# A change to a kernel

A Trainium2 kernel in Tile. Each change is traced through the code before it is run; then its result is given, and at the end why.

## The inputs

The reference program's inputs, by name, type and shape:

~~~text
x: float32 [32, 128, 128]
ctx_1024: float32 [32, 77, 128]
mask_1x1xSxS2_ik0: int32 [1, 1, 128, 77]
L0_xattn_W_q: float32 [128, 128]
L0_xattn_b_q: float32 [128]
L0_xattn_W_k: float32 [128, 128]
L0_xattn_b_k: float32 [128]
L0_xattn_W_v: float32 [128, 128]
L0_xattn_b_v: float32 [128]
L0_xattn_W_o: float32 [128, 128]
L0_xattn_b_o: float32 [128]
L0_ffn_Wp: float32 [128, 128]
L0_ffn_sim_matrix: float32 [8, 128]
L0_ffn_temperature: float32 []
L0_ffn_W1: float32 [8, 128, 512]
L0_ffn_b1: float32 [8, 512]
L0_ffn_W2: float32 [8, 512, 128]
L0_ffn_b2: float32 [8, 128]
~~~

## The kernel

This version passes the check below. Parts that the changes do not touch are left out, as marked.

~~~python
import math
from contextlib import ExitStack
import concourse.bass as bass
import concourse.tile as tile
from concourse import mybir
from concourse.masks import make_identity
from concourse._compat import with_exitstack
F32 = mybir.dt.float32
I32 = mybir.dt.int32
U32 = mybir.dt.uint32
BF16 = mybir.dt.bfloat16
AF = mybir.ActivationFunctionType
ALU = mybir.AluOpType
AX = mybir.AxisListType
PSUM = bass.MemoryType.PSUM
P = 128
NB = 32
S = 128
SK = 77
D = 128
H = 16
DK = D // H
G = 4
J = H // G
E = 8
F = 512
FC = F // P
BB = 4
NBLK = NB // BB
TB = BB * S
W = 256
WH = W // P
LIST = NB * S
NT = (2 * NB * S + E * (W - 1)) // W
EARLY = 5
NT1 = -(-(2 * EARLY * TB - E * (W - 1)) // W)
NT2 = NT - NT1
ROW = D + 1
NPART = 3 * H
SCALE = 1.0 / math.sqrt(DK)
WCOLS = F + FC * D + FC + D
AHEAD = 3
ZR = 8
FAR = 1 << 20
EPS_LN = 1e-5
EPS_L2SQ = 1e-24
NEG = -3e38
@with_exitstack
def kernel_body(
    ctx: ExitStack,
    tc: tile.TileContext,
    x: bass.AP,
# ... lines 53 to 70 left out
):
    nc = tc.nc
    cpool = ctx.enter_context(tc.tile_pool(name="const", bufs=1))
    keep = ctx.enter_context(tc.tile_pool(name="keep", bufs=1))
    ctx.enter_context(tc.manual_schedule())
    def const_load(shape, src, name, eng):
        t = cpool.tile(shape, F32, name=name)
        eng.dma_start(out=t, in_=src)
        return t
    wkT = const_load([D, D], wkT_d, "wkT", nc.scalar)
    wqT = const_load([D, D], wqT_d, "wqT", nc.scalar)
    bk = const_load([D, 1], bk_d, "bk", nc.scalar)
    mask_sb = cpool.tile([S, SK], I32, name="mask_sb")
# ... lines 84 to 86 left out
    def load_block():
        i = len(x2)
        x2.append(keep.tile([S, BB, D], F32, name=f"x2_{i}"))
        nc.sync.dma_start(
            out=x2[i], in_=x[i * BB : (i + 1) * BB].rearrange("b s d -> s b d")
        )
        ctxT.append(cpool.tile([D, BB * SK], F32, name=f"ctxT{i}"))
        nc.sync.dma_start(out=ctxT[i], in_=ctxT_d[:, i * BB * SK : (i + 1) * BB * SK])
# ... lines 95 to 97 left out
    idle = cpool.tile([P, 512], BF16, name="idle")
    nc.vector.memset(idle, 0.0)
    ident = cpool.tile([P, P], F32, name="ident")
    make_identity(nc, ident)
    neghalf = cpool.tile([P, NB], F32, name="neghalf")
    nc.gpsimd.memset(neghalf, -0.5)
    ones_bf = cpool.tile([P, P], BF16, name="ones_bf")
    nc.gpsimd.memset(ones_bf, 1.0)
    before = cpool.tile([P, P], BF16, name="before")
    nc.gpsimd.affine_select(
        before, ones_bf, pattern=[[1, P]], compare_op=ALU.is_gt, fill=0.0,
        base=0, channel_multiplier=-1,
    )
    sel = cpool.tile([P, H, SK], BF16, name="sel")
# ... lines 112 to 116 left out
    seen = cpool.tile([S, SK], F32, name="seen")
    nc.vector.memset(seen, NEG)
    zeros = cpool.tile([S, SK], F32, name="zeros")
    nc.vector.memset(zeros, 0.0)
    ones_k = cpool.tile([SK, SK], F32, name="ones_k")
    nc.vector.memset(ones_k, 1.0)
    wo = cpool.tile([P, 2, D], F32, name="wo")
    nc.gpsimd.memset(wo, 0.0)
    warm = cpool.tile([P, 1], F32, name="warm")
    nc.scalar.activation(warm, wo[:, 0, 0:1], AF.Sqrt)
    eps_ln = cpool.tile([P, 1], F32, name="eps_ln")
    nc.vector.memset(eps_ln, EPS_LN)
    ident_bf = cpool.tile([P, P], BF16, name="ident_bf")
    nc.vector.tensor_copy(ident_bf, ident)
    headmask = cpool.tile([P, J], F32, name="headmask")
# ... lines 132 to 137 left out
    lower = cpool.tile([P, 1], F32, name="lower")
# ... lines 139 to 144 left out
    upper = cpool.tile([P, 1], F32, name="upper")
    nc.vector.tensor_scalar(upper, lower, -1.0, 1.0, op0=ALU.mult, op1=ALU.add)
    hsel = cpool.tile([NPART, H], F32, name="hsel")
# ... lines 148 to 150 left out
    bqs = cpool.tile([D, 1], F32, name="bqs")
    def iota(shape, pattern, name, base=0, channel=0):
        t = cpool.tile(shape, F32, name=name)
        nc.gpsimd.iota(
            t, pattern=pattern, base=base, channel_multiplier=channel,
            allow_small_or_imprecise_dtypes=True,
        )
        return t
    vblks = []
    def clear_values():
        v = cpool.tile([SK, BB, H, 4 * DK], F32, name=f"vblk{len(vblks)}")
        nc.gpsimd.memset(v, 0.0)
        fields = v.rearrange("k b (a c h) e -> k b a c h e", a=2, h=2)
        for a in range(2):
            for h in range(2):
                at0 = 2 * DK * h + DK * (1 - a)
                nc.gpsimd.memset(fields[:, :, a, :, h, at0 : at0 + DK], 1.0)
        vblks.append(v)
    top = keep.tile([P, NB, 2], F32, name="top")
    nsq = keep.tile([P, NB], F32, name="nsq")
    run = keep.tile([P, E], F32, name="run")
    lists = nc.dram_tensor("lists", (E * LIST, ROW), F32, kind="Internal").ap()
    wall = nc.dram_tensor("wall", (E, P, WCOLS), F32, kind="Internal").ap()
    both = nc.dram_tensor("both", (2 * NB * S, D), F32, kind="Internal").ap()
    def unordered(ins, group):
        tc.declare_no_dep(ins.ins, group=group, reason="rows differ")
        tc.add_to_no_dep_group(group, ins.ins)
    def beyond(ins):
        tc.declare_no_dep(ins.ins, group="first tiles", reason="slots behind theirs")
        tc.add_to_no_dep_group("later slots", ins.ins)
    def behind(ins, product):
        if product is not None:
            tc.add_manual_dep(
                ins.ins, product.ins.name,
                mybir.DependencyInfo(
                    mybir.DependencyClass.Sync, mybir.DependencyReason.SCHED_ONLY
                ),
                reason="in step with TensorE",
            )
    def inverse_root(pool, out, v, tag):
        n = v.shape[-1]
        nc.gpsimd.tensor_tensor(out, v, neghalf[:, :n], ALU.pow)
        t = pool.tile([P, n], F32, tag=tag, name=tag)
        nc.gpsimd.tensor_tensor(t, out, out, ALU.mult)
        nc.gpsimd.tensor_tensor(t, t, v, ALU.mult)
        nc.gpsimd.tensor_scalar(t, t, -0.5, 1.5, op0=ALU.mult, op1=ALU.add)
        nc.gpsimd.tensor_tensor(out, out, t, ALU.mult)
    att = ExitStack()
    a1 = ctx.enter_context(tc.tile_pool(name="att1", bufs=1))
    p2 = ctx.enter_context(tc.tile_pool(name="att2", bufs=2))
    p3 = ctx.enter_context(tc.tile_pool(name="att3", bufs=3))
    psum = att.enter_context(tc.tile_pool(name="psum", bufs=1, space=PSUM))
    psA01 = psum.tile([P, 2, 512], F32, name="psA01")
    psA2 = psum.tile([P, 512], F32, name="psA2")
    psA3 = psum.tile([P, 512], F32, name="psA3")
    psB01 = psum.tile([P, 2, 512], F32, name="psB01")
    psB2 = psum.tile([P, 512], F32, name="psB2")
    psB3 = psum.tile([P, 512], F32, name="psB3")
    psA = [psA01[:, 0, :], psA01[:, 1, :], psA2, psA3]
    psB = [psB01[:, 0, :], psB01[:, 1, :], psB2, psB3]
    zrow = cpool.tile([P, ZR * ROW], F32, name="zrow")
    def clear(n):
        nc.sync.dma_start(
            out=lists[n * P * ZR : (n + 1) * P * ZR, :].rearrange("(p n) c -> p (n c)", n=ZR),
            in_=zrow,
        )
    made = {}
    def load_output():
        made["woT"] = const_load([D, D], woT_d, "woT", nc.sync)
        with nc.allow_non_contiguous_dma(reason="one column"):
            made["bv"] = const_load([D, 1], bv_d.rearrange("a d -> d a"), "bv", nc.sync)
        made["bo"] = const_load([P, D], bo_d.to_broadcast([P, D]), "bo", nc.sync)
        for n in range(H):
            a, m = divmod(n, H // 2)
            nc.sync.dma_start(
                out=wo[2 * DK * m + DK * a : 2 * DK * m + DK * (a + 1), a, :],
                in_=woT_d[n * DK : (n + 1) * DK, :],
            )
    def load_gate():
        made["wpT"] = const_load([D, D], wpT_d, "wpT", nc.sync)
        made["sim"] = const_load([E, D], sim_d, "sim", nc.sync)
        made["temp"] = const_load([P, 1], temp_d.to_broadcast([P, 1]), "temp", nc.sync)
        made["b2T"] = const_load([D, E], b2T_d, "b2T", nc.sync)
    def output_bias(bank):
        bvs = a1.tile([D, P], F32, name="bvs")
        nc.vector.tensor_copy(bvs, made["bv"].to_broadcast([D, P]))
        nc.tensor.matmul(bank[:, :D], bvs, made["woT"], start=True, stop=True)
        made["bias"] = a1.tile([P, D], F32, name="bias")
        nc.vector.tensor_tensor(made["bias"], bank[:, :D], made["bo"], ALU.add)
    def add_bias(i):
        nc.gpsimd.tensor_tensor(
            x2[i], x2[i], made["bias"].unsqueeze(1).to_broadcast([P, BB, D]), ALU.add
        )
    def expert_bias(bank):
        nc.tensor.transpose(bank[:E, :D], made["b2T"], ident)
        made["b2"] = a1.tile([E, D], F32, name="b2")
        nc.vector.tensor_copy(made["b2"], bank[:E, :D])
    def lay_out(e):
        if e < E:
# ... lines 250 to 253 left out
            )
            return
        with nc.allow_non_contiguous_dma(reason="a few bytes a partition, once"):
            nc.sync.dma_start(
                out=wall[:, :, F + FC * D : F + FC * D + FC].rearrange("e p c -> p e c"),
# ... lines 259 to 264 left out
    def similarity_norms():
        sq = a1.tile([E, D], F32, name="simsq")
        nc.vector.tensor_tensor(sq, made["sim"], made["sim"], ALU.mult)
        sn = a1.tile([P, 1], F32, name="simnorm")
        nc.vector.memset(sn, 1.0)
        nc.vector.tensor_reduce(sn[:E], sq, AX.X, ALU.add)
        nc.vector.tensor_scalar(sn[:E], sn[:E], EPS_L2SQ, None, op0=ALU.max)
        rn = a1.tile([P, 1], F32, name="simroot")
        inverse_root(a1, rn, sn, "simroot_t")
        made["rn"] = rn
    def similarities():
        made["simn"] = a1.tile([E, D], F32, name="simn")
        rtemp = a1.tile([P, 1], F32, name="rtemp")
        nc.vector.reciprocal(rtemp, made["temp"])
        nc.vector.tensor_scalar(
            made["simn"], made["sim"], made["rn"][:E], rtemp[:E], op0=ALU.mult, op1=ALU.mult
        )
    def turn_gate(bank):
        nc.tensor.transpose(bank[:, :E], made["simn"], ident[:E, :E])
        nc.tensor.transpose(bank[:, E : E + D], made["wpT"], ident)
        made["simT"] = a1.tile([D, E], F32, name="simT")
        nc.vector.tensor_copy(made["simT"], bank[:, :E])
        made["wp"] = a1.tile([D, D], F32, name="wp")
        nc.vector.tensor_copy(made["wp"], bank[:, E : E + D])
    def join_gate(bank):
        wps = made["wps"] = a1.tile([D, D + E], F32, name="wps")
        nc.vector.tensor_copy(wps[:, :D], made["wpT"])
        nc.tensor.matmul(bank[:, :E], made["wp"], made["simT"], start=True, stop=True)
        nc.vector.tensor_copy(wps[:, D:], bank[:, :E])
    mvs, inv, shift = {}, {}, {}
    def mv_of(k):
        if k not in mvs:
            mvs[k] = p2.tile([S, 2, BB, 2], F32, tag="mv", name="mv")
        return mvs[k]
    def stats(mv, src):
        st = p3.tile([S, nc.vector.BN_STATS_DIM], F32, tag="st", name="st")
        nc.vector.bn_stats(st, src)
        nc.vector.bn_aggr(mv, st)
    def stats1(i, b):
        stats(mv_of(i - 3)[:, 1, b, :], x2[i][:, b, :])
    def roots(k):
        lo, hi = (0 if k >= 0 else BB), (2 * BB if k + 3 < NBLK else BB)
        mv = mvs[k].rearrange("s a b c -> s (a b) c")
        ve = p2.tile([P, 2 * BB], F32, tag="ve", name="ve")
        rs = p2.tile([P, 2 * BB], F32, tag="rs", name="rs")
        sh = p2.tile([P, 2 * BB], F32, tag="sh", name="sh")
        cols = slice(lo, hi)
        nc.gpsimd.tensor_scalar(ve[:, cols], mv[:, cols, 1], EPS_LN, None, op0=ALU.add)
        inverse_root(p2, rs[:, cols], ve[:, cols], "rs_t")
        nc.gpsimd.tensor_tensor(sh[:, cols], mv[:, cols, 0], rs[:, cols], ALU.mult)
        nc.gpsimd.tensor_scalar(sh[:, cols], sh[:, cols], -1.0, None, op0=ALU.mult)
        inv[k], shift[k] = rs, sh
    def normed(dst, i, b, k, second):
        c = b + (0 if second else BB)
        nc.scalar.activation(
            dst, x2[i][:, b, :], AF.Identity,
            bias=shift[k][:, c : c + 1], scale=inv[k][:, c : c + 1],
        )
    xns, xnTs, qs, ks, kblks = {}, {}, {}, {}, {}
    def norm1(i):
        xns[i] = p2.tile([S, BB, D], F32, tag="xn", name="xn")
        for b in range(BB):
            normed(xns[i][:, b, :], i, b, i - 3, False)
    def turn1(i, bank):
        for b in range(BB):
            nc.tensor.transpose(bank[:, b * S : (b + 1) * S], xns[i][:, b, :], ident)
        xnTs[i] = p2.tile([D, TB], F32, tag="xnT", name="xnT")
        nc.scalar.copy(xnTs[i], bank)
    def project_q(i, bank):
        nc.tensor.matmul(bank, wqT, xnTs[i], start=True, stop=True)
        qs[i] = p2.tile([D, TB], F32, tag="q", name="q")
        nc.scalar.activation(qs[i], bank, AF.Identity, bias=bqs, scale=SCALE)
    def project_k(i, bank):
        nc.tensor.matmul(bank[:, : BB * SK], wkT, ctxT[i], start=True, stop=True)
        ks[i] = p2.tile([D, BB, SK], F32, tag="k", name="k")
        nc.scalar.activation(
            ks[i].rearrange("d b k -> d (b k)"), bank[:, : BB * SK], AF.Identity, bias=bk
        )
    def spread_k(i):
        kblks[i] = p2.tile([D, BB, J, SK], F32, tag="kblk", name="kblk")
        for j in range(J):
            nc.scalar.activation(
                kblks[i][:, :, j, :], ks[i], AF.Copy, scale=headmask[:, j : j + 1]
            )
    def project_v(i, bank):
        for b in range(BB):
            nc.tensor.matmul(
                bank[:SK, b * D : (b + 1) * D], ctxT[i][:, b * SK : (b + 1) * SK], wvT,
                start=True, stop=True,
            )
        src = bank[:SK].rearrange("k (b a c h d) -> k b a c h d", b=BB, a=2, h=2, d=DK)
        dst = vblks[i % 2].rearrange("k b (a c h) e -> k b a c h e", a=2, h=2)
        for a in range(2):
            for h in range(2):
# ... lines 359 to 361 left out
                )
    mxs, parts, pTs, cTs, sums, quotients, scores, turned = ({} for _ in range(8))
    def maxima(t):
        i, b = divmod(t, BB)
        for g in range(G):
            nc.tensor.matmul(
                psA[g][:, : J * SK], ident_bf, maskq.rearrange("s j k -> s (j k)"),
                start=True, stop=False,
            )
        for g in range(G):
            rows = slice(32 * g, 32 * g + 32)
            scores[t] = nc.tensor.matmul(
                psA[g][:, : J * SK],
                qs[i][rows, b * S : (b + 1) * S],
                kblks[i][rows, b].rearrange("d j k -> d (j k)"),
                start=False, stop=True,
            )
        mxs[t] = p3.tile([S, H], F32, tag="mx", name="mx")
# ... lines 380 to 390 left out
    def split(t):
        p = p3.tile([S, 3, H], BF16, tag="parts", name="parts")
        r = p3.tile([S, H], F32, tag="rest", name="rest_m")
        nc.gpsimd.tensor_copy(p[:, 0, :], mxs[t])
        nc.gpsimd.tensor_tensor(r, mxs[t], p[:, 0, :], ALU.subtract)
        nc.gpsimd.tensor_copy(p[:, 1, :], r)
        nc.gpsimd.tensor_tensor(p[:, 2, :], r, p[:, 1, :], ALU.subtract)
        parts[t] = p
    def turn_parts(t):
        turned[t] = nc.tensor.matmul(
            psA[3][:NPART, :S], parts[t].rearrange("s n h -> s (n h)"), ident_bf,
            start=True, stop=True,
        )
        nc.scalar.copy(adds[t % 3][:NPART], psA[3][:NPART, :S])
    def exponentials(t):
        i, b = divmod(t, BB)
        for j in range(J):
            for g in range(G):
                rows = slice(32 * g, 32 * g + 32)
                nc.tensor.matmul(
                    psB[g][:SK, j * S : (j + 1) * S],
                    kblks[i][rows, b, j, :],
                    qs[i][rows, b * S : (b + 1) * S],
                    start=(j == 0), stop=False,
                )
        for g in range(G):
            for j in range(J):
                nc.tensor.matmul(
                    psB[g][:SK, j * S : (j + 1) * S], sel[: NPART + SK, g * J + j, :],
                    adds[t % 3], start=False, stop=(j == J - 1),
                )
        pTs[t] = p2.tile([SK, H, S], F32, tag="pT", name="pT")
        nc.scalar.activation(
            pTs[t][:, : 2 * J, :].rearrange("k (g j) s -> k g (j s)", g=2),
            psB01[:SK], AF.Exp,
        )
        for g in (2, 3):
            nc.scalar.activation(
                pTs[t][:, g * J : (g + 1) * J, :].rearrange("k j s -> k (j s)"),
                psB[g][:SK], AF.Exp,
            )
    def context(t):
        i, b = divmod(t, BB)
        pc = psB[0][:, : 2 * S].rearrange("p (a s) -> p a s", a=2)
        for a in range(2):
            for h in range(2):
                for c in range(4):
                    n = a * (H // 2) + 2 * c + h
                    sums[t] = nc.tensor.matmul(
                        pc[32 * c : 32 * c + 32, a, :], vblks[i % 2][:, b, n, :],
                        pTs[t][:, n, :], start=(h == 0), stop=(h == 1),
                    )
        cs = p2.tile([P, 2, S], F32, tag="cs", name="cs")
        nc.scalar.copy(cs, pc)
        dn = p2.tile([P, S], F32, tag="dn", name="dn")
        nc.scalar.activation(dn, pc[:, 0, :], AF.Copy, scale=upper)
        nc.vector.scalar_tensor_tensor(
            dn, cs[:, 1, :], lower, dn, op0=ALU.mult, op1=ALU.add
        )
        nc.vector.reciprocal(dn, dn)
        quotients[t] = cs, dn
    def divide(t):
        cs, dn = quotients[t]
        rd = p2.tile([P, S], F32, tag="rd", name="rd")
        nc.vector.stream_shuffle(rd, dn, [p ^ DK for p in range(32)])
        cTs[t] = p2.tile([P, 2, S], F32, tag="cT", name="cT")
        nc.vector.tensor_tensor(
            cTs[t], cs, rd.unsqueeze(1).to_broadcast([P, 2, S]), ALU.mult
        )
    def output(t):
        i, b = divmod(t, BB)
        po = psA[1][:, :D]
        for a in range(2):
            nc.tensor.matmul(
                po, cTs[t][:, a, :], wo[:, a, :], start=(a == 0), stop=(a == 1)
            )
        nc.vector.tensor_tensor(x2[i][:, b, :], po, x2[i][:, b, :], ALU.add)
        stats(mv_of(i)[:, 0, b, :], x2[i][:, b, :])
    rows, xn2Ts, gates, hots, picks, places, slots = ({} for _ in range(7))
    def norm2(k):
        rows[k] = p2.tile([P, 2, BB, ROW], F32, tag="rows", name="rows")
        nc.gpsimd.iota(
            rows[k][:, :, :, D : D + 1].bitcast(I32),
            pattern=[[1, 2], [2 * S, BB], [0, 1]],
            base=2 * S * BB * k, channel_multiplier=2,
        )
        for b in range(BB):
            normed(rows[k][:, 0, b, :D], k, b, k, True)
        nc.scalar.copy(rows[k][:, 1, :, :D], rows[k][:, 0, :, :D])
    def turn2(k, bank):
        for b in range(BB):
            nc.tensor.transpose(bank[:, b * S : (b + 1) * S], rows[k][:, 0, b, :D], ident)
        xn2Ts[k] = p2.tile([D, TB], F32, tag="xn2T", name="xn2T")
        nc.scalar.copy(xn2Ts[k], bank)
    def project_gate(k, h, bank):
        if h == 0:
            gates[k] = p2.tile([P, BB, E], F32, tag="gate", name="gate")
        pp = bank[:, : 2 * (D + E)].rearrange("s (b e) -> s b e", b=2)
        for b in range(2):
            c = 2 * h + b
            nc.tensor.matmul(
                pp[:, b, :], xn2Ts[k][:, c * S : (c + 1) * S], made["wps"], start=True, stop=True
            )
        for b in range(2):
            junk = p2.tile([S, D], F32, tag="junk", name="junk")
# ... lines 496 to 501 left out
    def choose(k, h):
        gate = gates[k]
        if h == 0:
            bests[k] = p2.tile([P, BB, E], F32, tag="best", name="best")
            ats[k] = p2.tile([P, BB, E], U32, tag="at", name="at")
        for b in (2 * h, 2 * h + 1):
            nc.vector.max(bests[k][:, b, :], gate[:, b, :])
            nc.vector.max_index(ats[k][:, b, :], bests[k][:, b, :], gate[:, b, :])
    def mark(k):
        nc.vector.tensor_copy(top[:, k * BB : (k + 1) * BB, :], bests[k][:, :, 0:2])
        atf = p2.tile([P, BB, 2], F32, tag="atf", name="atf")
        nc.vector.tensor_copy(atf, ats[k][:, :, 0:2])
        hot = p2.tile([P, BB, 2, E], F32, tag="hot", name="hot")
# ... lines 515 to 520 left out
        pick = p2.tile([P, BB, E], BF16, tag="pick", name="pick")
        nc.vector.tensor_tensor(pick, hot[:, :, 0, :], hot[:, :, 1, :], ALU.max)
        hots[k], picks[k] = hot, pick
    def scale_chosen():
        nc.gpsimd.tensor_scalar(nsq, nsq, EPS_L2SQ, None, op0=ALU.max)
        rn = keep.tile([P, NB], F32, name="rn")
        inverse_root(keep, rn, nsq, "rn_t")
        nc.gpsimd.tensor_tensor(
            top, top, rn.unsqueeze(2).to_broadcast([P, NB, 2]), ALU.mult
        )
    def count(k, bank):
        pick = picks[k]
        before_ps, all_ps = bank[:, : BB * E], bank[:, 256 : 256 + E]
        nc.tensor.matmul(
            before_ps, before, pick.rearrange("p b e -> p (b e)"), start=True, stop=False
        )
        for b in range(BB - 1):
            nc.tensor.matmul(
                before_ps[:, (b + 1) * E :].rearrange("p (n e) -> p n e", e=E),
                ones_bf,
                pick[:, b : b + 1, :].to_broadcast([P, BB - 1 - b, E]),
                start=False, stop=(b == BB - 2),
            )
        for b in range(BB):
            nc.tensor.matmul(
                all_ps, ones_bf, pick[:, b, :], start=(b == 0), stop=(b == BB - 1)
            )
        places[k] = p2.tile([P, BB, E], F32, tag="place", name="place")
        nc.vector.tensor_tensor(
            places[k],
            before_ps.rearrange("p (b e) -> p b e", e=E),
            run.unsqueeze(1).to_broadcast([P, BB, E]),
            ALU.add,
        )
        nc.vector.tensor_tensor(run, all_ps, run, ALU.add)
    def slot_of(k):
        hot = hots[k]
        for n in range(2):
            nc.gpsimd.tensor_tensor(hot[:, :, n, :], hot[:, :, n, :], places[k], ALU.mult)
        slotf = p2.tile([P, BB, 2], F32, tag="slotf", name="slotf")
        nc.vector.tensor_reduce(
            slotf.rearrange("p b k -> p (b k)"),
            hot.rearrange("p b k e -> p (b k) e"), AX.X, ALU.add,
        )
        slots[k] = p2.tile([P, BB, 2], U32, tag="slot", name="slot")
        nc.vector.tensor_scalar(slots[k], slotf, float(FAR), None, op0=ALU.add)
    def send(k, lo, hi, after=None):
        for n in range(lo, hi):
            b, c = divmod(n, 2)
            ins = nc.gpsimd.indirect_dma_start(
                out=lists,
                out_offset=bass.IndirectOffsetOnAxis(ap=slots[k][:, b, c : c + 1], axis=0),
                in_=rows[k][:, c, b, :],
                in_offset=None,
                bounds_check=E * LIST - 1,
                oob_is_err=False,
            )
            unordered(ins, "lists")
# ... lines 579 to 582 left out
    def keep_going(n):
        for _ in range(n):
            nc.tensor.matmul(psA[3], idle[:, :P], idle, start=True, stop=True)
    def roots_of(i):
        mv = mvs[i - 3].rearrange("s a b c -> s (a b) c")[:, BB:]
        ve = a1.tile([P, BB], F32, name=f"first_ve{i}")
        rs = a1.tile([P, 2 * BB], F32, name=f"first_rs{i}")
        sh = a1.tile([P, 2 * BB], F32, name=f"first_sh{i}")
        nt = a1.tile([P, BB], F32, name=f"first_nt{i}")
        r = rs[:, BB:]
        nc.scalar.activation(r, mv[:, :, 1], AF.Sqrt, bias=eps_ln)
        def rest():
            nc.vector.tensor_scalar(ve, mv[:, :, 1], EPS_LN, None, op0=ALU.add)
            nc.vector.reciprocal(r, r)
            nc.vector.tensor_tensor(nt, r, r, ALU.mult)
            nc.vector.tensor_tensor(nt, nt, ve, ALU.mult)
            nc.vector.tensor_scalar(nt, nt, -0.5, 1.5, op0=ALU.mult, op1=ALU.add)
            nc.vector.tensor_tensor(r, r, nt, ALU.mult)
            nc.vector.scalar_tensor_tensor(
                sh[:, BB:], mv[:, :, 0], -1.0, r, op0=ALU.mult, op1=ALU.mult
            )
            inv[i - 3], shift[i - 3] = rs, sh
        return rest
    clear_values()
    keep_going(7)
    project_k(0, psB[2])
    for b in range(BB):
        stats1(0, b)
    first = roots_of(0)
    spread_k(0)
    nc.vector.copy_predicated(seen, mask_sb, zeros)
    first()
    xns[0] = p2.tile([S, BB, D], F32, tag="xn", name="xn")
    for b in range(BB):
        nc.vector.tensor_scalar(
            xns[0][:, b, :], x2[0][:, b, :],
            inv[-3][:, BB + b : BB + b + 1], shift[-3][:, BB + b : BB + b + 1],
            op0=ALU.mult, op1=ALU.add,
        )
    keep_going(6)
    nc.tensor.transpose(psA[0][:SK, :S], seen, ident)
    keep_going(2)
    for b in range(BB):
        nc.tensor.transpose(psB[0][:, b * S : (b + 1) * S], xns[0][:, b, :], ident)
    xnTs[0] = p2.tile([D, TB], F32, tag="xnT", name="xnT")
    nc.vector.tensor_copy(xnTs[0], psB[0])
    nc.vector.tensor_scalar(bqs, bq, SCALE, None, op0=ALU.mult)
    keep_going(2)
    project_q(0, psB[1])
    for b in range(BB):
        stats1(1, b)
    second = roots_of(1)
    nc.scalar.activation(warm, warm, AF.Exp)
    maskq = cpool.tile([S, J, SK], BF16, name="maskq")
    nc.vector.tensor_copy(maskq, seen.unsqueeze(1).to_broadcast([S, J, SK]))
    seenT = a1.tile([SK, S], F32, name="seenT")
    nc.vector.tensor_copy(seenT, psA[0][:SK, :S])
    vis = a1.tile([SK, S], F32, name="vis")
    nc.vector.tensor_scalar(vis, seenT, -1.0, None, op0=ALU.is_ge)
    nc.tensor.matmul(psA[1][:SK, :S], ones_k, vis, start=True, stop=True)
    keep_going(2)
    nc.vector.reciprocal(vis, psA[1][:SK, :S])
    second()
    maskT = a1.tile([SK, S], BF16, name="maskT")
# ... lines 647 to 649 left out
    nc.vector.tensor_scalar(
        sel[:NPART], hsel.unsqueeze(2).to_broadcast([NPART, H, SK]), -1.0, None,
        op0=ALU.mult,
    )
    load_block()
    load_output()
    load_gate()
    adds = []
    for n in range(3):
        m = a1.tile([NPART + SK, S], BF16, name=f"adds{n}")
        nc.sync.dma_start(out=m[NPART:], in_=maskT)
        adds.append(m)
    tb = ctx.enter_context(tc.tile_pool(name="tab", bufs=1))
    taken = tb.tile([P, E], F32, name="taken")
    upto = tb.tile([P, E, E], F32, name="upto")
    where, voids = [], []
    def set_up():
        made["iota_e"] = iota([P, E], [[1, E]], "iota_e")
        made["iota_t"] = iota([P, NT2], [[1, NT2]], "iota_t")
        made["iota_w"] = iota([P, WH], [[P, WH]], "iota_w", channel=1)
        made["begin"] = iota([P, E], [[LIST, E]], "begin", base=-FAR)
        nc.vector.tensor_copy(run, made["begin"])
        nc.vector.tensor_tensor(
            upto,
            made["iota_e"].unsqueeze(1).to_broadcast([P, E, E]),
            made["iota_e"].unsqueeze(2).to_broadcast([P, E, E]),
            ALU.is_le,
        )
    def table(name, nt, rest):
        def new(shape, what, dtype=F32):
            return tb.tile(shape, dtype, name=what + name)
        def by_tile(t):
            return t.unsqueeze(2).to_broadcast([P, nt, E])
        def by_expert(t):
            return t.unsqueeze(1).to_broadcast([P, nt, E])
        count = new([P, E], "count")
        nc.vector.tensor_tensor(count, run, made["begin"], ALU.subtract)
        yield
        whole_i = new([P, E], "whole_i", I32)
        nc.vector.tensor_scalar(
            whole_i, count, float(W - 1 if rest else 0), None, op0=ALU.add
        )
        yield
        nc.vector.tensor_scalar(
            whole_i, whole_i, int(math.log2(W)), None, op0=ALU.arith_shift_right
        )
        yield
        tiles = new([P, E], "tiles")
        nc.vector.tensor_copy(tiles, whole_i)
        yield
        if rest:
            nc.vector.tensor_tensor(tiles, tiles, taken, ALU.subtract)
            yield
        to = new([P, E, E], "to")
        nc.vector.tensor_tensor(
            to, upto, tiles.unsqueeze(1).to_broadcast([P, E, E]), ALU.mult
        )
        yield
        cum = new([P, E], "cum")
        nc.vector.tensor_reduce(cum, to, AX.X, ALU.add)
        yield
        past = new([P, nt, E], "past")
        nc.vector.tensor_tensor(
            past, by_expert(cum), by_tile(made["iota_t"][:, :nt]), ALU.is_le
        )
        yield
        of = new([P, nt], "of")
        nc.vector.tensor_reduce(of, past, AX.X, ALU.add)
        yield
        nc.vector.tensor_tensor(past, past, by_expert(tiles), ALU.mult)
        yield
        skip = new([P, nt], "skip")
        nc.vector.tensor_reduce(skip, past, AX.X, ALU.add)
        yield
        nc.vector.tensor_tensor(skip, made["iota_t"][:, :nt], skip, ALU.subtract)
        yield
        w = new([P, nt, 2], "where", I32)
        if rest:
            own = new([P, nt, E], "own")
            nc.vector.tensor_tensor(own, by_expert(made["iota_e"]), by_tile(of), ALU.is_equal)
            yield
            has = new([P, nt, E], "has")
            nc.vector.tensor_tensor(has, own, by_expert(count), ALU.mult)
            yield
            left = new([P, nt], "left")
            nc.vector.tensor_reduce(left, has, AX.X, ALU.add)
            yield
            nc.vector.tensor_tensor(own, own, by_expert(taken), ALU.mult)
            yield
            before_it = new([P, nt], "before_it")
            nc.vector.tensor_reduce(before_it, own, AX.X, ALU.add)
            yield
            nc.vector.tensor_tensor(skip, skip, before_it, ALU.add)
            yield
            nc.vector.scalar_tensor_tensor(
                skip, of, float(E), skip, op0=ALU.is_lt, op1=ALU.mult
            )
            yield
            nc.vector.tensor_scalar(of, of, float(E - 1), None, op0=ALU.min)
            yield
            nc.vector.scalar_tensor_tensor(
                left, skip, -float(W), left, op0=ALU.mult, op1=ALU.add
            )
            yield
        else:
            nc.vector.tensor_tensor(taken, cum, tiles, ALU.subtract)
            yield
            nc.vector.tensor_scalar(
                taken, taken, -1.0, float(nt), op0=ALU.mult, op1=ALU.add
            )
            yield
            nc.vector.tensor_scalar(taken, taken, 0.0, None, op0=ALU.max)
            yield
            nc.vector.tensor_tensor(taken, taken, tiles, ALU.min)
            yield
        nc.vector.tensor_copy(w[:, :, 0], of)
        yield
        nc.vector.tensor_scalar(skip, skip, float(W), None, op0=ALU.mult)
        yield
        nc.vector.scalar_tensor_tensor(
            w[:, :, 1], of, float(LIST), skip, op0=ALU.mult, op1=ALU.add
        )
        where.extend(w[:, t, :] for t in range(nt))
        yield
        if rest:
            void = new([P, nt, WH], "void")
            nc.vector.tensor_tensor(
                void,
                left.unsqueeze(2).to_broadcast([P, nt, WH]),
                made["iota_w"].unsqueeze(1).to_broadcast([P, nt, WH]),
                ALU.is_le,
            )
            yield
            voidi = new([P, nt, WH], "voidi", I32)
            nc.vector.tensor_scalar(voidi, void, float(FAR), None, op0=ALU.mult)
            voids.extend(voidi[:, t, :] for t in range(nt))
            yield
    def go_on(steps, n=None):
        for at, _ in enumerate(steps):
            if at + 1 == n:
                return
    w_pool = ctx.enter_context(tc.tile_pool(name="weights", bufs=AHEAD + 1))
    x_pool = ctx.enter_context(tc.tile_pool(name="slots", bufs=AHEAD + 1))
    h_pool = ctx.enter_context(tc.tile_pool(name="h", bufs=3))
    f3 = ctx.enter_context(tc.tile_pool(name="ffn3", bufs=3))
    y_pool = ctx.enter_context(tc.tile_pool(name="y", bufs=12))
    l_pool = ctx.enter_context(tc.tile_pool(name="last", bufs=6))
    fetched, turned_rows, hidden, goes, ys = {}, {}, {}, {}, {}
    def fetch(t):
        e = nc.values_load(
            where[t][0:1, 0:1], engines=[mybir.EngineType.SP], min_val=0, max_val=E - 1
        )
        s0 = nc.values_load(
            where[t][0:1, 1:2], engines=[mybir.EngineType.SP],
            min_val=0, max_val=E * LIST - W,
        )
        xt = x_pool.tile([P, WH, ROW], F32, tag="xt", name="xt")
        ins = nc.sync.dma_start(
            out=xt, in_=lists[bass.ds(s0, W), :].rearrange("(h p) c -> p h c", p=P)
        )
        if t < NT1:
            tc.declare_no_dep(ins.ins, group="later slots", reason="slots before theirs")
            tc.add_to_no_dep_group("first tiles", ins.ins)
        w = w_pool.tile([P, WCOLS], F32, tag="w", name="w")
        nc.sync.dma_start(
            out=w, in_=wall[bass.ds(e, 1)].rearrange("a p c -> p (a c)")
        )
        fetched[t] = xt, w
    def turn(t):
        px = ps_x.tile([D, WH, P], F32, tag="px", name="px")
        for h in range(WH):
            nc.tensor.transpose(px[:, h, :], fetched[t][0][:, h, :D], ident)
        xT = f3.tile([D, W], F32, tag="xT", name="xT")
        nc.vector.tensor_copy(xT, px.rearrange("d h p -> d (h p)"))
        turned_rows[t] = xT
    def destination(t):
        to = y_pool.tile([P, WH], I32, tag="to", name="to")
        nc.vector.tensor_scalar(
            to, fetched[t][0][:, :, D].bitcast(I32), 2 * NB * S - 1, None,
            op0=ALU.bitwise_and,
        )
        if t >= NT1:
            nc.vector.tensor_tensor(to, to, voids[t - NT1], ALU.bitwise_or)
        goes[t] = to
    def first_product(t, c):
        w = fetched[t][1]
        ph = ps_h.tile([P, W], F32, tag="ph", name="ph")
        product = nc.tensor.matmul(
            ph, w[:, c * P : (c + 1) * P], turned_rows[t], start=True, stop=True
        )
        nc.scalar.activation(
            hidden[t][:, c, :], ph, AF.Gelu,
            bias=w[:, F + FC * D + c : F + FC * D + c + 1],
        )
        return product
    def second_product(t, h, c, py):
        w = fetched[t][1]
        return nc.tensor.matmul(
            py[:, h, :],
            hidden[t][:, c, h * P : (h + 1) * P],
            w[:, F + c * D : F + (c + 1) * D],
            start=(c == 0), stop=(c == FC - 1),
        )
    def results(t, py):
        ys[t] = y_pool.tile([P, WH, D], F32, tag="y", name="y")
        nc.vector.tensor_tensor(
            ys[t], py,
            fetched[t][1][:, F + FC * D + FC :].unsqueeze(1).to_broadcast([P, WH, D]),
            ALU.add,
        )
    def scatter(t, h, after):
        ins = nc.gpsimd.indirect_dma_start(
            out=both,
            out_offset=bass.IndirectOffsetOnAxis(
                ap=goes[t][:, h : h + 1].bitcast(U32), axis=0
            ),
            in_=ys[t][:, h, :],
            in_offset=None,
            bounds_check=2 * NB * S - 1,
            oob_is_err=False,
        )
        unordered(ins, "both")
        behind(ins, after)
    table1 = table("1", NT1, False)
    table2 = table("2", NT2, True)
    for t in range(NB + 3):
        i, r = divmod(t, BB)
        k = i - 2
        def block(n):
            return 0 <= n < NBLK
# ... lines 880 to 896 left out
        if r in (1, 2) and block(i + 2):
            for b in (0, 1):
                stats1(i + 2, 2 * (r - 1) + b)
        if r == 2 and block(k):
            choose(k, 0)
        if t == 2 or (r == 0 and 0 < i < NBLK):
            add_bias(i)
        if r == 3:
# ... lines 905 to 933 left out
        if 0 <= t - 9 <= E:
            lay_out(t - 9)
        if r == 0 and block(k):
            turn2(k, psA2)
        if r == 1 and block(k):
            project_gate(k, 0, psA2)
        if r == 2 and block(i + 1):
            project_q(i + 1, psA2)
        if 0 <= t - 3 < NB:
# ... lines 943 to 947 left out
        if 0 <= t - 2 < NB:
            context(t - 2)
        if r == 1 and block(i + 1):
            turn1(i + 1, psB2)
        if r == 1 and block(k):
            project_gate(k, 1, psB3)
        if r == 2 and block(i + 1):
            project_k(i + 1, psB2)
        if r == 3 and block(i + 1):
            project_v(i + 1, psB2)
        if t == 0:
            project_v(0, psB2)
        if r == 3 and block(k):
            count(k, psB3)
        if 0 <= t - 2 < NB:
            divide(t - 2)
        if t >= (EARLY + 2) * BB:
            go_on(table1, 4)
    go_on(table1)
    for t in range(AHEAD):
        fetch(t)
    att.close()
    ps_x = ctx.enter_context(tc.tile_pool(name="ps_x", bufs=1, space=PSUM))
    ps_h = ctx.enter_context(tc.tile_pool(name="ps_h", bufs=4, space=PSUM))
    ps_y = ctx.enter_context(tc.tile_pool(name="ps_y", bufs=2, space=PSUM))
    ps_g = ctx.enter_context(tc.tile_pool(name="ps_g", bufs=1, space=PSUM))
    lent = ps_g.tile([P, 512], F32, name="lent")
    k = NBLK - 1
    turn(0)
    held = []
    sends = {0: [(k - 2, 6), (k - 2, 7)]}
    for t in range(1, 5):
        sends[t] = [(k - 1, n) for n in (2 * t - 2, 2 * t - 1)]
    for t in range(5, 9):
        sends[t] = [(k, n) for n in (2 * t - 10, 2 * t - 9)]
    for t in range(NT + 1):
        if t == 0:
            roots(k)
            choose(k - 1, 0)
            choose(k - 1, 1)
            mark(k - 1)
        if t == 1:
            norm2(k)
            slot_of(k - 1)
        if t == 2:
            turn2(k, lent)
        if t == 3:
            project_gate(k, 0, lent)
        if t == 4:
            choose(k, 0)
            choose(k, 1)
            mark(k)
        if t == 5:
            slot_of(k)
        if t == 12:
            scale_chosen()
        if t + AHEAD < NT:
            fetch(t + AHEAD)
        if t < NT:
            destination(t)
            hidden[t] = h_pool.tile([P, FC, W], F32, tag="hT", name="hT")
        if t > 0:
            py = ps_y.tile([P, WH, D], F32, tag="py", name="py")
        for c in range(FC):
            if t < NT:
                product = first_product(t, c)
            if c == 1 and t + 1 < NT:
                turn(t + 1)
            if t > 0:
                for n in range(c * WH, (c + 1) * WH):
                    product = second_product(t - 1, n // FC, n % FC, py)
            if c in ((0, 2) if t < 9 or t % 2 == 0 else (0, 1, 3)):
                if t in sends:
                    b, n = sends[t].pop(0)
                    send(b, n, n + 1, product)
                elif held:
                    scatter(*held.pop(0), product)
        if t == 0:
            count(k - 1, lent)
        if t == 3:
            project_gate(k, 1, lent)
        if t == 4:
            count(k, lent)
        if t > 0:
            results(t - 1, py)
            held += [(t - 1, h) for h in range(WH)]
        if 5 <= t <= 8:
            go_on(table2, 9 if t < 8 else None)
    for n in held:
        scatter(*n, None)
    prob = keep.tile([P, 2, NB], F32, name="prob")
    nc.vector.tensor_tensor(prob[:, 1, :], top[:, :, 1], top[:, :, 0], ALU.subtract)
    nc.scalar.activation(prob[:, 1, :], prob[:, 1, :], AF.Exp)
    nc.vector.tensor_scalar(prob[:, 0, :], prob[:, 1, :], 1.0, None, op0=ALU.add)
    nc.vector.reciprocal(prob[:, 0, :], prob[:, 0, :])
    nc.vector.tensor_tensor(prob[:, 1, :], prob[:, 1, :], prob[:, 0, :], ALU.mult)
    results_of = []
    for i in range(NBLK):
        yb = l_pool.tile([S, BB, 2, D], F32, tag="yb", name="yb")
        nc.sync.dma_start(
            out=yb.rearrange("p b k d -> p b (k d)"),
            in_=both[2 * TB * i : 2 * TB * (i + 1), :].rearrange(
                "(b p k) d -> p b (k d)", p=S, k=2
            ),
# ... lines 1052 to 1070 left out
def kernel(**inputs):
    import numpy as _np
    import concourse.bacc as _bacc
    import concourse.tile as _tile
    from concourse import mybir as _mybir
    from concourse.bass_utils import run_bass_kernel_spmd as _run
    a = {k: _np.asarray(v) for k, v in inputs.items()}
    att, ffn = "L0_xattn_", "L0_ffn_"
    laid = {
        "x": a["x"],
        "ctxT": a["ctx_1024"].transpose(2, 0, 1).reshape(D, NB * SK),
        "mask": a["mask_1x1xSxS2_ik0"].reshape(S, SK),
        "wqT": a[att + "W_q"].T,
        "bq": a[att + "b_q"].reshape(D, 1),
        "wkT": a[att + "W_k"].T,
        "bk": a[att + "b_k"].reshape(D, 1),
        "wvT": a[att + "W_v"].T,
        "bv": a[att + "b_v"].reshape(1, D),
        "woT": a[att + "W_o"].T,
        "bo": a[att + "b_o"].reshape(1, D),
        "wpT": a[ffn + "Wp"].T,
        "sim": a[ffn + "sim_matrix"],
# ... lines 1093 to 1097 left out
    }
    nc = _bacc.Bacc("TRN2", target_bir_lowering=False, num_devices=1)
    arrays, args = {}, []
    for name, v in laid.items():
        v = _np.ascontiguousarray(v)
        arrays[f"in_{name}_dram"] = v
        args.append(
            nc.dram_tensor(
# ... lines 1106 to 1108 left out
    args.append(
        nc.dram_tensor("out_0_dram", (NB, S, D), _mybir.dt.float32, kind="ExternalOutput").ap()
# ... lines 1111 to 1116 left out
~~~

## The check

Each version is built for the chip and then run in the instruction-level simulator with its race detector on. The run must end, and the outputs must be finite and agree with the reference within bounds. A version can fail by a data race, a semaphore race, a deadlock, NaN or inf, wrong values, a read of memory that it has not written, or a refusal by the build. The simulator fills memory that was never written with NaN and refuses most reads of bytes that still belong to an earlier tile. Tile gives a tile its slot at its first write; tiles of one tag take their slots in the order in which the code first writes them, while other ready work may be reordered; a deadlock over slots is found when the kernel is built. The race detector takes semaphore waits and drains, with what follows from them, as order. Queue order serves between TensorE's matmuls and transposes, except in the row-tile case below; on another engine it does not order a compute instruction's write after an earlier compute instruction's read, whatever the distance. It also counts as data races, when nothing orders them, two engines on one PSUM bank and 32-partition quadrant, reads included; two matmuls from different row tiles of one tiling mode into one bank and quadrant; and two Pool instructions in which different Q7 cores both read or both write the same 16 partitions, the cores being counted from each operand's start partition. A wait on an engine's compute instruction covers its earlier compute instructions. Most reads of SBUF or PSUM bytes last written under another tensor's name are refused, padding included.

## Change 1, to the kernel above

~~~diff
--- before.py
+++ after.py
@@ -35,6 +35,7 @@
 EARLY = 5
 NT1 = -(-(2 * EARLY * TB - E * (W - 1)) // W)
 NT2 = NT - NT1
+MAYBE = 36
 ROW = D + 1
 NPART = 3 * H
 SCALE = 1.0 / math.sqrt(DK)
@@ -750,6 +751,9 @@
             nc.vector.scalar_tensor_tensor(
                 left, skip, -float(W), left, op0=ALU.mult, op1=ALU.add
             )
+            yield
+            many = made["many"] = new([P, 1], "many", I32)
+            nc.vector.tensor_copy(many, cum[:, E - 1 :])
             yield
         else:
             nc.vector.tensor_tensor(taken, cum, tiles, ALU.subtract)
@@ -980,7 +984,7 @@
         sends[t] = [(k - 1, n) for n in (2 * t - 2, 2 * t - 1)]
     for t in range(5, 9):
         sends[t] = [(k, n) for n in (2 * t - 10, 2 * t - 9)]
-    for t in range(NT + 1):
+    def tile_of(t, goes_on):
         if t == 0:
             roots(k)
             choose(k - 1, 0)
@@ -1001,17 +1005,17 @@
             slot_of(k)
         if t == 12:
             scale_chosen()
-        if t + AHEAD < NT:
+        if goes_on and t + AHEAD < NT:
             fetch(t + AHEAD)
-        if t < NT:
+        if goes_on:
             destination(t)
             hidden[t] = h_pool.tile([P, FC, W], F32, tag="hT", name="hT")
         if t > 0:
             py = ps_y.tile([P, WH, D], F32, tag="py", name="py")
         for c in range(FC):
-            if t < NT:
+            if goes_on:
                 product = first_product(t, c)
-            if c == 1 and t + 1 < NT:
+            if c == 1 and goes_on and t + 1 < NT:
                 turn(t + 1)
             if t > 0:
                 for n in range(c * WH, (c + 1) * WH):
@@ -1030,11 +1034,27 @@
             count(k, lent)
         if t > 0:
             results(t - 1, py)
-            held += [(t - 1, h) for h in range(WH)]
+            held.extend((t - 1, h) for h in range(WH))
         if 5 <= t <= 8:
             go_on(table2, 9 if t < 8 else None)
-    for n in held:
-        scatter(*n, None)
+    def wind_up(t):
+        tile_of(t, False)
+        while held:
+            scatter(*held.pop(0), None)
+    for t in range(MAYBE):
+        tile_of(t, True)
+    many = nc.values_load(made["many"][0:1, 0:1], min_val=0, max_val=NT2)
+    def reach(t):
+        if t == NT:
+            return wind_up(t)
+        waiting = list(held)
+        with tc.If(many > t - NT1) as more:
+            tile_of(t, True)
+            reach(t + 1)
+        held[:] = waiting
+        with more.Else():
+            wind_up(t)
+    reach(MAYBE)
     prob = keep.tile([P, 2, NB], F32, name="prob")
     nc.vector.tensor_tensor(prob[:, 1, :], top[:, :, 1], top[:, :, 0], ALU.subtract)
     nc.scalar.activation(prob[:, 1, :], prob[:, 1, :], AF.Exp)
~~~

### Trace

1. The diff, hunk by hunk.
 - `MAYBE = 36` is a new constant.
 - `table(..., rest=True)` gains `many`, an I32 `[P, 1]` tile from pool `tb`, copied from `cum[:, E - 1 :]`, plus one more `yield`.
 - The tile loop becomes `tile_of(t, goes_on)`. `t < NT` becomes `goes_on`, affecting tags `xt`, `w`, `to`, `hT`, `ph`, `px` and `xT`.
 - `held +=` becomes `held.extend`. The trailing scatter loop moves into `wind_up`.
 - Tiles 0 to 35 run unconditionally. `many` is loaded into registers, and `reach(36)` nests three `tc.If`/`Else` pairs.

2. Constants. NT = (8192 + 2040) // 256 = 39. NT1 = ceil(3080 / 256) = 13. NT2 = 26. `reach` sees t = 36, 37, 38 and then 39 = NT. Its conditions are `many > 23`, `many > 24` and `many > 25`.

3. Does `many` hold the number of live tiles in the second table? `upto[p, e, e']` is `e' <= e`, since `iota_e.unsqueeze(1)` varies along the last axis. `cum[:, 7]` is therefore the sum of all eight `tiles`, after `tiles - taken`. Rounded-up tile counts total between 32 and 39. The first table takes 13 of them: its whole tiles number at least 13 once the early blocks are counted, which is how NT1 was formed. So `many` lies in 19 to 26, inside `min_val=0, max_val=NT2`. Global tile t is live exactly when t - 13 < `many`, and that is the condition written.

4. Is `cum` still intact when it is copied? After the reduce, `cum` is only read, by `past`; the `rest` arm alters `skip`, `of`, `left` and `own`. The copy is VectorE, SBUF to SBUF, F32 to I32, on small integers. The new tile is named `many2`, so it clashes with nothing, and a one-element column is negligible growth. `cum` is produced and read on VectorE. The Trainium skill's VectorE page warns that its drain does not make a same-engine read-after-write safe; here several instructions lie between, and Tile records the dependency between `cum` and the copy.

5. Does the extra `yield` cut the generator short? `go_on(table2, 9 if t < 8 else None)` takes 9 steps at t = 5, 6 and 7. At t = 8, n is None, so it is exhausted. `made["many"]`, `where` and `voids` are all filled by the end of t = 8. The first uses are `fetch(13)` at t = 10, `destination(13)` at t = 13, and the register load after t = 35. That closes it.

6. Python scoping in `tile_of`. `py`, `product`, `b`, `n` and `c` are assigned and read inside one call. `k` is only read and stays NBLK - 1. With `held += ...` inside the function, `held` would have become local and unbound; the diff writes `held.extend`, so the outer list is used. With `goes_on` False and t > 0, `product` is assigned by `second_product` before any scatter reads it. `sends` ends at key 8, so no send lies in a branch.

7. First trips. At t = 0, `goes_on` is True, and `fetch(3)`, `destination(0)`, four first products, `turn(1)` and `count(k - 1, lent)` come as before. A middle trip, t = 20, is unchanged. At t = 35, `fetch(38)` was already issued in iteration 35, since 35 + 3 < 39; `turn(36)` is done and `results(34)` adds two held entries. All instructions up to here match the old order.

8. How long is `held` at the branch? Iterations 1 to 8 add 16 and pop none. From 9 on, an even t pops 2 and adds 2, while an odd t pops 3 and adds 2. The odd values 9 to 35 number 14, so 2 remain: `(34, 0), (34, 1)`. The `y` tag holds 12 slots, with around nine live at the peak near t = 8, as before. In the branch region about two are live, so a cycle over slots is not formed there.

9. Else at 36. `held[:] = waiting` restores `(34, 0), (34, 1)` and emits no instruction, so `Else` still directly follows its `If`. `tile_of(36, False)` makes `py`, runs eight second products on `hidden[35]` and `fetched[35]`, and scatters tile 34 at c = 0 and c = 2. It then runs `results(35)`, and `wind_up` scatters both halves of tile 35. Does it read anything made only in the If? `hidden[35]`, `goes[35]` and `fetched[35]` were written outside. `ys[35]` was rebound in the If body, but `results` rebinds it to a fresh tile in the Else before its scatter reads it. No stale handle remains.

10. If at 36. `tile_of(36, True)`: 39 < 39 is false, so there is no fetch. `destination(36)` reads `voids[23]`, `hidden[36]` takes an `hT` slot last used by tile 33, `first_product` uses `turned_rows[36]`, and `turn(37)` runs. Inner level 37: `held` is `(35, 0), (35, 1)`; t = 37 has three scatter places, pops two, and the third finds `held` empty and skips. Its Else, `wind_up(37)`, needs `hidden[36]` and `goes[36]`, both written in the enclosing If body. At t = 38, `turn(39)` is suppressed by `t + 1 < NT`. Level 39 runs `wind_up(39)`, which uses `hidden[38]`.

11. Are output rows lost on a skipped path? For a tile past the last live one, `of` = 8 before the clamp. Thus `own` is all zero, `left` = 0, and `skip` is zeroed by `of < E`. Every `iota_w` value is >= 0, so each slot is void, and ORing FAR puts all its rows past `bounds_check`. The skipped scatters wrote nothing. The fetches of tiles 36 to 38 stay unconditional and read from 7 * LIST, legal under `E * LIST - W`.

12. Tiles left unread. On the Else path, `xT` 36 and the loads `xt`/`w` 37 and 38 have no consumer. No later code allocates from those tags, so no slot handover depends on them. `yb` comes from `l_pool`, a different pool.

13. Ordering around the branches. `behind` ties each in-branch scatter that is given a product to a product of the same branch, and `wind_up`'s own scatters pass None, so no wait of `behind` names an instruction on an untaken path. The `both` group only waives scatter against scatter; destination rows of live tiles are distinct. The later `yb` loads read `both` and are outside that group in the printed lines, so Tile must order them after whichever branch ran. PE writes to `py` and the VectorE read in `results` keep their tile dependencies. The Trainium skill states that a compute semaphore rises with the producing instruction and a DMA's by 16. How Tile equalises these counts between branches of unequal DMA number is builder behaviour, not visible here.

14. The register load. `values_load` without `engines` presumably serves every engine that must branch. Its source was written at t = 7, and `fetch` uses the same `[0:1, 0:1]` form on I32. Only SP use is proven by the passing code. Whether every engine accepts it is a residual question, not a shown fault.

15. Activation tables. Branch bodies use Gelu, which is already active; Exp follows the join. The Trainium skill says the back end places loads per block, so either path meets a valid set.

16. Weighing. No certain fault was found. The riskiest new access is the `yb` load from `both` after scatters that lie in alternative nested branches. It is closed by those scatters being traced with dependencies waived only inside group `"both"`. Remaining risk lies in branch support: a build refusal, or unmatched semaphore counts at the join. The forecast is a pass.

Verdict before the run: it passes the check (chance of passing: 71 in 100).

### Result

The version deadlocked.

~~~text
DeadlockException: Deadlock detected!
Tile hT_6791 (needed by I-6787, BassTileConditionalBlock from kernel.py::1051) is waiting for a slot of tag 'hT' (without tag= or offset=, a tile's tag is its name) of pool 'h' (bufs=3); only 2 of that tag's slots are held (by hT_6696, hT_6752), but this control-flow block can't start until as many are free as its body uses.
If the tiles on a line above must be live at the same time, raise bufs= for their tag or give some of them another tag.
  line 1132, in kernel: with _tile.TileContext(nc) as tc:
~~~

## Trying a fix

The message says the block I-6787, opened by `with tc.If(many > t - NT1) as more:`, cannot start: it needs slots of `hT` (bufs=3), and hT_6696 and hT_6752 hold two. By order these are `hidden[34]` and `hidden[35]`; hT_6791 is `hidden[36]`. The change's recursive `reach(t + 1)` keeps `hidden[36]` and `hidden[37]` live around nested blocks that read them, and adds `hidden[38]`: three slots. Both arms read `hidden[35]`, so it cannot be freed first; at least four are needed. `xT` is nearly as tight: 37 and 38 inside, 36 outside, and 35 if freed late. The branches need slots of their own. More `hT` slots cost 4 KiB each; the six `yb` slots have that size and are first written after the branches.

~~~diff
--- before.py
+++ after.py
@@ -824,5 +824,8 @@
         for h in range(WH):
             nc.tensor.transpose(px[:, h, :], fetched[t][0][:, h, :D], ident)
-        xT = f3.tile([D, W], F32, tag="xT", name="xT")
+        if t <= MAYBE:
+            xT = f3.tile([D, W], F32, tag="xT", name="xT")
+        else:
+            xT = l_pool.tile([D, W], F32, tag="yb", name="xT_late")
         nc.vector.tensor_copy(xT, px.rearrange("d h p -> d (h p)"))
         turned_rows[t] = xT
@@ -1010,5 +1013,8 @@
         if goes_on:
             destination(t)
-            hidden[t] = h_pool.tile([P, FC, W], F32, tag="hT", name="hT")
+            if t < MAYBE:
+                hidden[t] = h_pool.tile([P, FC, W], F32, tag="hT", name="hT")
+            else:
+                hidden[t] = l_pool.tile([P, FC, W], F32, tag="yb", name="hT_late")
         if t > 0:
             py = ps_y.tile([P, WH, D], F32, tag="py", name="py")
~~~

The outer block no longer asks for `hT` or `xT`; it takes three hidden tiles and two turned tiles from the six free `yb` slots, so five suffice and no memory is added. The later `yb` loads wait for the block, as they already must for its scatters. The remaining risk is a hidden shortage of `px`, `ph` or `py` in the nested blocks, since PSUM is full, or a fault at the join of the branches. A pass is somewhat likelier than not. Chance of passing: 60 in 100.

The patched version passed the check.

The run confirms that moving the late `hidden` and `xT` tiles to `yb` slots cures the deadlock for the check; the patched version was not run on a chip. The `xT` hunk is not proven alone. "By order these are `hidden[34]` and `hidden[35]`" is an inference: the level may be the second, with 35 and 36 held, and then hT_6791 is `hidden[37]`. Branch tiles now share six slots with the later `yb` loads.

## Why change 1 failed

The reason comes from the message: as it puts it, this control-flow block can't start until as many of tag `hT`'s slots are free as its body uses. A tile written outside and read in either arm keeps its slot meanwhile. Before the change the same tiles stood in straight code, where `hidden[t - 1]` was released after its last product and its slot could be handed on. At either level `bufs=3` is one slot short.

On a chip. The build stops while the instructions are being ordered, so no program exists and nothing reaches a chip.

The trace in hindsight. Step 10 went wrong. It wrote that "`hidden[36]` takes an `hT` slot last used by tile 33" and treated the If body like straight code, without counting the `hT` tiles of all three nested bodies against `bufs=3`. Step 9 had even established that the Else reads `hidden[35]`.

Step 8 asked about slots across the branch for tag `y` only, which has 12. Step 12 reasoned only that no later code allocates from the tags left unread, and it listed the unused loads incompletely: on the Else path the weights `w` of tile 36 are unused too.

The sums of steps 2, 3 and 8 hold. Steps 13, 14 and 16 placed the residual risk in semaphore counts, register loads and branch support, and step 16 forecast a pass without a slot count for `hT`. The patched version passed with the branches, the register load and the join unchanged, so those were not faults for the check.

To carry over. When unrolled iterations move into `tc.If` or Else bodies, count for each tag the tiles that the whole If/Else block uses, those of both its arms and of its nested blocks included, plus any others written outside that keep their slots meanwhile, and compare the sum with `bufs`: a sum within `bufs` leaves the block enough slots, and a larger one needs a look at which slots are free there, at each nested block too.
